# A change to a kernel

A Trainium2 kernel in raw Bass. Each change is traced through the code before it is run; then its result is given, and at the end why.

## The inputs

From the reference program:

~~~python
kernel_name = 'mk_hybrid_d1_jaxref_r8_9e6b59'
~~~

The reference program's inputs, by name, type and shape:

~~~text
L0_attn_a_x: float32 [8, 256, 256]
L0_attn_a_w_qkv: float32 [256, 768]
L0_attn_a_w_out: float32 [256, 256]
L0_attn_a_q_gain: float32 [16]
L0_attn_b_key: float32 [2, 256, 256]
L0_attn_b_value: float32 [2, 256, 256]
L0_attn_b_Wqkv: float32 [768, 256]
L0_attn_b_Wproj: float32 [256, 256]
L0_attn_b_bproj: float32 [256]
L0_ffn_router_w: float32 [256, 64]
L0_ffn_router_bias: float32 [64]
L0_ffn_wg: float32 [64, 256, 64]
L0_ffn_wu: float32 [64, 256, 64]
L0_ffn_wd: float32 [64, 64, 256]
L0_ffn_swg: float32 [2, 256, 256]
L0_ffn_swu: float32 [2, 256, 256]
L0_ffn_swd: float32 [2, 256, 256]
~~~

## The kernel

This version passes the check below. Parts that the changes do not touch are left out, as marked.

~~~python
from contextlib import ExitStack
import numpy as np
import concourse.bass as bass
from concourse import mybir
F32 = mybir.dt.float32
BF16 = mybir.dt.bfloat16
I32 = mybir.dt.int32
U32 = mybir.dt.uint32
ALU = mybir.AluOpType
ACT = mybir.ActivationFunctionType
AX = mybir.AxisListType
P = 128
B, S, D = 8, 256, 256
NT = B * S // P
TB = S // P
GT = 4
GROUPS = NT // GT
KC = D // P
H, HD = 16, 16
VW = 32
E, FF, K = 64, 64, 4
# ... lines 22 to 28 left out
EPS_LN, EPS_UNIT = 1e-5, 1e-6
# ... lines 30 to 36 left out
class Signal:
    def __init__(self, sem, per_run):
        self.sem, self.per_run = sem, per_run
# ... lines 40 to 56 stand in the diff
            return ctx.enter_context(nc.sbuf_tensor(name, shape, dt))
        def signal(name, per_run=0):
            return Signal(ctx.enter_context(nc.semaphore(name)), per_run)
        X = sb("X", [P, NT, D])
        stats = sb("stats", [P, NT, 6])
        mv = sb("mv", [P, NT, 2])
        ve = sb("ve", [P, NT])
        rstd = sb("rstd", [P, NT])
# ... lines 65 to 70 left out
        mhalf = sb("mhalf", [P, NT])
        xn = sb("xn", [P, TB, D])
        xt = sb("xt", [P, KC, S])
        ident = sb("ident", [P, P])
        cb = sb("cb", [P, 5 * P], BF16)
        identb, mask_s, mask_t, ltri, onesb = (cb[:, i * P:(i + 1) * P] for i in range(5))
# ... lines 77 to 86 stand in the diff
        wqk = [w[:, 0:1024].rearrange("p (c n) -> p c n", c=KC) for w in weights]
        wv = [w[:, 1024:1536].rearrange("p (c n) -> p c n", c=KC) for w in weights]
        wo = [w[:, 1536:2048].rearrange("p (c n) -> p c n", c=KC) for w in weights]
        bproj = sb("bproj", [P, D])
# ... lines 91 to 97 left out
        swd = sb("swd", [P, SC, D])
        oh = sb("oh", [P, NT, K, E], BF16)
# ... lines 100 to 102 left out
        big = sb("big", [P, 2 * NT * D])
        v_all = big[:, 0:NT * D].rearrange("p (i h d) -> p i h d", i=NT, h=H)
# ... lines 105 to 110 left out
        cload = arena[:, 0:5 * P]
        gu_slot = [arena[:, 2048 * i:2048 * i + 2048] for i in range(4)] + [weights[0][:, :]]
        down_slot = [arena[:, 8192 + 1024 * i:9216 + 1024 * i] for i in range(4)] + [tables[:, :]]
# ... lines 114 to 118 left out
        xpair = [big[:, 512 * i:512 * i + 512].rearrange("p (t d) -> p t d", t=2) for i in range(XRING)]
        gring = [spill[:, D * i:D * (i + 1)] for i in range(12)] + [tables[:, D * i:D * (i + 1)] for i in range(GRING - 12)]
# ... lines 121 to 131 stand in the diff
        ot = [tmp[:, 7168 + 256 * i:7424 + 256 * i] for i in range(2)]
        yrow = tmp[:, 7680:8192]
# ... lines 134 to 157 left out
        tiles = [tmp[:, 1792:1856], tmp[:, 1856:1920]]
# ... lines 159 to 177 left out
        zero = sb("zero", [P, D])
        ps = [ctx.enter_context(nc.psum_tensor(f"ps{i}", [P, 512], F32)) for i in range(8)]
        cload_in = signal("cload_in")
        consts_in, later_in, x_in = signal("consts_in"), signal("later_in"), [signal(f"x_in{q}") for q in range(4)]
# ... lines 182 to 194 stand in the diff
        vb_ready, vpad = signal("vb_ready", 8), signal("vpad", 1)
        s1_done, mx_ready, mT_done = signal("s1_done", 128), signal("mx_ready", 128), signal("mT_done", 16)
# ... lines 197 to 209 left out
        cum_ready, rp_ready = signal("cum_ready", GROUPS), signal("rp_ready", NT - GT)
        slot_ready, tef_ready, teT_done, te_ready = signal("slot_ready", 4), signal("tef_ready", 1), signal("teT_done", 1), signal("te_ready", 1)
        zeroed, scattered = signal("zeroed"), signal("scattered", 16 * NT * K)
# ... lines 213 to 220 left out
        y_zeroed = signal("y_zeroed")
        g_in = [signal(f"g_in{i}", 16 * NT * K // GRING) for i in range(GRING)]
# ... lines 223 to 230 stand in the diff
        for r in range(2):
            CONSTS += [(wqk[r], f"wqk{r}"), (wv[r], f"wv{r}"), (wo[r], f"wo{r}")]
        LATER = 16 * (len(CONSTS) - len(FIRST) - 1 + 6)
# ... lines 234 to 237 left out
        epsu = sb("epsu", [P, 1])[:, :]
        bias_added, stat_a = signal("bias_added"), signal("stat_a", 2 * B)
        yT1_done, yt1_ready, op1_done, x1_added = (signal(n) for n in ("yT1_done", "yt1_ready", "op1_done", "x1_added"))
        stat_b, settled = signal("stat_b"), signal("settled")
# ... lines 242 to 246 left out
        def barrier(e, name):
            barriers[name] = barriers.get(name, 0) + 1
            e.drain().then_inc(phase_end.sem, 1)
            e.wait_ge(phase_end.sem, 3 * barriers[name])
# ... lines 251 to 265 left out
                    e.dma_start(dn[FF * half:FF * half + FF, :, a, :], down[half, a]).then_inc(fixed_in[i].sem, 16)
        def score_bank(n):
# ... lines 268 to 280 stand in the diff
                             zero[:, :].rearrange("p (a d) -> p a d", a=1).broadcast_to([P, n, D])).then_inc(zeroed.sem, 16)
            for part in range(3):
                for half in range(2):
                    sp.dma_start(hot[KR + 8 * part:KR + 8 * part + 8, 8 * half:8 * half + 8], t["ident"][0:8, 0:8]).then_inc(later_in.sem, 16)
            sp.wait_ge(setup_done.sem, 2)
            for r in range(2):
                def store_parts(b):
                    sp.wait_ge(*p3_ready(r, b + 1))
                    dst = parts[b].rearrange("s q n -> (s q) n").rearrange("(d k h) n -> h d k n", d=HD, h=8)
                    for h8 in range(8):
                        sp.dma_start(dst[h8], pt[b % 2][HD * h8:HD * h8 + HD].rearrange("p s (c n) -> p (s c) n", c=4)
                                     ).then_inc(parts_stored[b % 2].sem, 16)
                def load_stack(b):
                    for side, dst in ((0, qs[b % 3]), (1, ks[b % 3])):
                        for n, term in enumerate(TERMS):
                            src = parts[b].rearrange("s q n -> (s q) n").rearrange("(d k h) n -> k d h n", d=HD, h=H)[term[side] * 2 + side]
# ... lines 297 to 331 left out
                if r == 0:
                    for b in range(B):
                        n = NTILE // B
                        sp.dma_start(yd.rearrange("(p a) d -> p a d", a=NTILE)[64:, b * n:b * n + n, :],
                                     zero[64:, :].rearrange("p (a d) -> p a d", a=1).broadcast_to([64, n, D])).then_inc(y_zeroed.sem, 16)
# ... lines 337 to 342 left out
            for i in range(0, NT, TB):
                sp.wait_ge(*g_used(1, (i + TB) * K))
                sp.dma_start(out_tiles[:, i:i + TB, :], X[:, i:i + TB, :]).then_inc(stored.sem, 16)
            sp.wait_ge(stored.sem, 16 * NT // TB)
        @block.gpsimd
# ... lines 348 to 360 stand in the diff
                    pool.tensor_copy(ks[i][KR:KM, :, :], hot[KR:KM, :].rearrange("p (h o) -> p h o", o=1).broadcast_to([KM - KR, H, S])
                                     ).then_inc(hot_ready.sem, 1)
# ... lines 363 to 365 left out
                else:
                    pool.wait_ge(*g_used(0, NT * K))
# ... lines 368 to 370 left out
                pool.wait_ge(*v_out(r, 8))
                pool.wait_ge(*p3_ready(r, B))
# ... lines 373 to 389 left out
                for s in range(B + 1):
# ... lines 391 to 396 left out
                    if s < B and r == 1:
                        xb = X[:, s * TB:s * TB + TB, :]
                        pool.wait_ge(*neg_spread(r, 2 * s + 1))
                        pool.tensor_tensor(xb, xb, bproj[:, :].rearrange("p (a d) -> p a d", a=1).broadcast_to([P, TB, D]),
                                           ALU.add).then_inc(bias_added.sem, 1)
                        pool.wait_ge(bias_added.sem, s + 1)
                    if s == 0:
                        for i in range(2):
# ... lines 405 to 412 stand in the diff
                pool.wait_ge(zeroed.sem, 16 * B)
                pool.wait_ge(*rn_ready(r, GT))
                pool.wait_ge(*rp_ready(r, NT - GT))
                for i in range(NT):
                    if i % 4 == 0:
                        pool.wait_ge(*slot_ready(r, i // 4 + 1))
                    for k in range(K):
                        pool.indirect_dma_start(xd[:, :], bass.IndirectOffsetOnAxis(ap=slot[:, i, k:k + 1], axis=0),
# ... lines 421 to 457 left out
        def _(pe):
# ... lines 459 to 468 left out
            def late_out(run, b):
                pe.wait_ge(*sg_ready(run, 2 * b + 2))
                pe.wait_ge(*sx_added(run, b))
                for tt in range(TB):
                    for ch in range(SC):
                        mm = pe.matmul(ps[6][:, tt * D:(tt + 1) * D], late_g[b - EARLY][:, ch, tt * P:(tt + 1) * P],
# ... lines 475 to 481 stand in the diff
                        pe.wait_ge(*xt_ready(r, s))
                        for tt in range(TB):
                            for c in range(KC):
# ... lines 485 to 498 stand in the diff
                            for j in range(2):
                                col = side * D + j * P
                                for c in range(KC):
# ... lines 502 to 530 stand in the diff
                    late_out(0, EARLY)
                    for b in range(B + 1):
                        project_step(b, b % 2, [b < B, b >= 1])
# ... lines 534 to 537 left out
                barrier(pe, "pe")
# ... lines 539 to 541 left out
                def scores(b, h):
# ... lines 543 to 547 left out
                    for tt in range(TB):
                        keys = (tt + 1) * P if causal(r) else S
                        at = tt * P if causal(r) else tt * S
# ... lines 551 to 612 left out
                for s in range(B + 2):
                    first, second, third = s < B, 1 <= s <= B, s >= 2
# ... lines 615 to 669 left out
                def logits(g):
# ... lines 671 to 674 left out
                    for a in range(GT):
                        at = a * E
# ... lines 677 to 680 left out
                def ranks(g):
# ... lines 682 to 684 left out
                    for a in range(GT):
                        at = ps[6][:, a * E:(a + 1) * E]
# ... lines 687 to 784 left out
        def _(act):
            def copy(dst, src):
                return act.activation(dst, src, ACT.Copy)
            act.wait_ge(x_in[3].sem, 16)
            for dst, name in CONSTS:
                if name not in FIRST:
                    act.dma_start(dst, t[name][:, 2048:] if name == "cload" else t[name]).then_inc((cload_in if name == "cload" else later_in).sem, 16)
            act.wait_ge(setup_done.sem, 3)
            def late_tanh(run, b, half):
                act.wait_ge(*gu_done(run, 2 * b + half + 1))
# ... lines 795 to 804 stand in the diff
                        act.wait_ge(*xT_done(r, s))
# ... lines 806 to 857 stand in the diff
                    for b in range(B + 1):
                        project_step(b, b % 2, [b < B, b >= 1])
                        if b < 2:
                            late_tanh(0, EARLY + 1, b)
                barrier(act, "act")
                def take_turned(b):
                    act.wait_ge(yT_done.sem, b + 1)
                    act.wait_ge(op_done.sem, b)
                    copy(yt, ps[6][:, :]).then_inc(yt_ready.sem, 1)
                def take_maxima(b, q):
                    act.wait_ge(*mT_done(r, b * 2 + q + 1))
                    act.wait_ge(*neg_spread(r, b * 2 + q - 1))
                    copy(negmax[KR:KM, q, :], ps[7][KR:KM, 0:S]).then_inc(neg_out.sem, 1)
# ... lines 871 to 880 left out
                for s in range(B + 2):
                    first, second, third = s < B, 1 <= s <= B, s >= 2
# ... lines 883 to 904 left out
                def exponents(g):
                    act.wait_ge(*nmx_ready(r, g + 1))
                    for a in range(GT):
                        at = a * E
# ... lines 909 to 957 left out
                if r == 1:
                    barrier(act, "act")
# ... lines 960 to 962 left out
        @block.vector
        def _(dve):
# ... lines 965 to 993 stand in the diff
                    dve.wait_ge(*g_in[i * TB * K + m](run, 16 * (b // 2 + 1) if isinstance(b, int) else (b - i + 2) * 8))
                    if k:
                        dve.wait_ge(*g_used(run, b * TB * K + (m - 1)))
                        settle()
                    at = bass.ds(b * TB + tt, 1)
                    xr = X[:, at, :].rearrange("p a d -> p (a d)")
                    dve.scalar_tensor_tensor(out=xr, in0=gring[i * TB * K + m], scalar=comb[:, at, k:k + 1].rearrange("p a o -> p (a o)"),
                                             in1=xr, op0=ALU.mult, op1=ALU.add).then_inc(g_used.sem, 1)
            def batch_norm(b):
                dve.wait_ge(*g_used(0, (b + 1) * TB * K))
                settle()
                for tt in range(TB):
                    dve.bn_stats(bstats[:, tt, :], X[:, bass.ds(b * TB + tt, 1), :].rearrange("p a d -> p (a d)")).then_inc(bstat_done.sem, 1)
# ... lines 1007 to 1027 left out
            def split_last(b):
                dve.wait_ge(*p2_ready(1, b + 1))
                dve.tensor_tensor(pt[b % 2][:, 2, :], res, pt[b % 2][:, 1, :], ALU.subtract).then_inc(p3_ready.sem, 1)
            def late_gate(run, b, half):
                dve.wait_ge(*sth_ready(run, 2 * b + half + 1))
                dve.scalar_tensor_tensor(out=late_th[half], in0=late_th[half], scalar=1.0, in1=ps[4][:, :],
                                         op0=ALU.add, op1=ALU.mult).then_inc(sga_ready.sem, 1)
                dve.wait_ge(*sga_ready(run, 2 * b + half + 1))
                settle()
                dve.scalar_tensor_tensor(out=late_g[b - EARLY][:, 2 * half:2 * half + 2, :].rearrange("p c n -> p (c n)"),
                                         in0=late_th[half], scalar=0.5, in1=ps[5][:, :],
                                         op0=ALU.mult, op1=ALU.mult).then_inc(sg_ready.sem, 1)
            def late_add(run, b):
                dve.wait_ge(*sd_done(run, b + 1))
                xb = X[:, b * TB:b * TB + TB, :]
# ... lines 1043 to 1089 stand in the diff
                        if b < B:
                            combine(0, b, b % 2, range(0, 2))
                        if b == 0:
# ... lines 1093 to 1163 left out
                for s in range(B + 2):
                    first, second, third = s < B, 1 <= s <= B, s >= 2
# ... lines 1166 to 1179 left out
                if r == 1:
                    dve.wait_ge(bias_added.sem, B)
                    for b in range(B + 1):
                        if b < B:
                            dve.wait_ge(op1_done.sem, b + 1)
                            xb = X[:, b * TB:b * TB + TB, :]
                            dve.tensor_tensor(xb, xb, ps[6 + b % 2][:, :].rearrange("p (t d) -> p t d", t=TB), ALU.add).then_inc(x1_added.sem, 1)
                        if b >= 1:
                            dve.wait_ge(x1_added.sem, b)
                            for i in range((b - 1) * TB, b * TB):
                                dve.bn_stats(stats[:, i, :], X[:, i, :]).then_inc(stat_a.sem, 1)
                barrier(dve, "dve")
                dve.wait_ge(*stat_a(r, 2 * B))
                for i in range(NT):
# ... lines 1194 to 1200 stand in the diff
                dve.memset(tiles[1], 0.0).then_inc(cum0.sem, 1)
                dve.tensor_scalar(old_at, iot[:, :], float(P), None, ALU.mult).then_inc(cum0.sem, 1)
# ... lines 1203 to 1307 left out
                def shared_gate(s):
                    for half in range(2):
                        lo, hi = half * 512, (half + 1) * 512
                        dve.wait_ge(*sth_ready(r, s * 2 + half + 1))
                        dve.scalar_tensor_tensor(out=sth[:, lo:hi], in0=sth[:, lo:hi], scalar=1.0, in1=ps[half][:, :],
                                                 op0=ALU.add, op1=ALU.mult).then_inc(sga_ready.sem, 1)
# ... lines 1314 to 1316 left out
                        dve.scalar_tensor_tensor(out=sg[s % 2][:, 2 * half:2 * half + 2, :].rearrange("p c n -> p (c n)"),
                                                 in0=sth[:, lo:hi], scalar=0.5, in1=ps[2 + half][:, :],
                                                 op0=ALU.mult, op1=ALU.mult).then_inc(sg_ready.sem, 1)
                def add_shared(s):
# ... lines 1321 to 1327 stand in the diff
                pick(0)
                place(0)
# ... lines 1330 to 1333 left out
                dve.wait_ge(*rp_ready(r, NT - GT))
# ... lines 1335 to 1394 left out
def constants():
    eye = np.eye(P, dtype=np.float32)
    cload = np.zeros((P, 2048 + 5 * P), np.float32)
    sel = cload[:, 0:2048].reshape(P, H, P)
    for part in range(3):
# ... lines 1400 to 1404 left out
    half = HD // 2
    rotm = np.zeros((P, P), np.float32)
# ... lines 1407 to 1410 left out
    cs = np.stack([np.cos(theta), np.sin(theta)]).astype(np.float32)
    cs = np.ascontiguousarray(cs[:, :, np.arange(P) % half].transpose(2, 0, 1))
    headsum = np.zeros((P, 32), np.float32)
    headsum[np.arange(P), np.arange(P) // HD] = 1.0
    headsel = np.zeros((P, 2 * KC, P), np.float32)
    for c in range(2 * KC):
        headsel[32 * c + np.arange(P) // HD, c, np.arange(P)] = 1.0
    return dict(cload=cload, ident=eye, rotm=rotm, cs=cs, headsum=headsum, headsel=headsel,
                iot=np.tile(np.arange(E, dtype=np.float32), (P, 1)), jcol=np.arange(P, dtype=np.float32)[:, None])
# ... lines 1420 to 1441 left out
def kernel(**inputs):
# ... lines 1443 to 1448 left out
    t["parts"] = nc.dram_tensor("parts", (B, 3, 2 * D, S), BF16, kind="Internal").ap()
# ... lines 1450 to 1454 left out
~~~

## The check

Each version is built for the chip and then run in the instruction-level simulator with its race detector on. The run must end, and the outputs must be finite and agree with the reference within bounds. A version can fail by a data race, a semaphore race, a deadlock, NaN or inf, wrong values, a read of memory that it has not written, or a refusal by the build. The simulator fills memory that was never written with NaN and refuses most reads of bytes that still belong to an earlier tile. The race detector takes semaphore waits and drains, with what follows from them, as order. Queue order serves between TensorE's matmuls and transposes, except in the row-tile case below; on another engine it does not order a compute instruction's write after an earlier compute instruction's read, whatever the distance. It also counts as data races, when nothing orders them, two engines on one PSUM bank and 32-partition quadrant, reads included; two matmuls from different row tiles of one tiling mode into one bank and quadrant; and two Pool instructions in which different Q7 cores both read or both write the same 16 partitions, the cores being counted from each operand's start partition. A wait on an engine's compute instruction covers its earlier compute instructions. Most reads of SBUF or PSUM bytes last written under another tensor's name are refused, padding included.

## Change 1, to the kernel above

~~~diff
--- before.py
+++ after.py
@@ -40,17 +40,6 @@
     def __call__(self, run, count):
         value = count + run * self.per_run
         return self.sem, (max(value, 0) if isinstance(value, int) else value)
-def pipeline(eng, items, depth, unroll, step):
-    first = 2 * depth
-    loops = (items - first) // unroll
-    flags = lambda s: [0 <= s - d < items for d in range(depth + 1)]
-    for s in range(first):
-        step(s, s % unroll, flags(s))
-    with eng.Fori(0, loops) as i:
-        for j in range(unroll):
-            step(i * unroll + (first + j), (first + j) % unroll, [True] * (depth + 1))
-    for s in range(first + loops * unroll, items + depth):
-        step(s, s % unroll, flags(s))
 def build(nc, t):
     with ExitStack() as ctx:
         def sb(name, shape, dt=F32):
@@ -77,10 +66,7 @@
         hot = sb("hot", [P, H])
         mparts = sb("mparts", [P, 2, TB, 24], BF16)
         negmax = sb("negmax", [P, 2, S], BF16)
-        rotm = sb("rotm", [P, P])
-        headsum = sb("headsum", [P, 32])
         tables = sb("tables", [P, 1024])
-        headsel = tables[:, 0:512].rearrange("p (c n) -> p c n", c=2 * KC)
         cs = tables[:, 512:1024].rearrange("p (a n) -> p a n", a=2)
         gain = sb("gain", [P, KC])
         weights = [sb(f"weights{r}", [P, 2048]) for r in range(2)]
@@ -121,11 +107,12 @@
         tmp = sb("tmp", [P, 8800])
         qr = [tmp[:, 0:1024], tmp[:, 1024:2048]]
         sq = tmp[:, 2048:3072]
-        nrm = tmp[:, 3072:3328]
-        rinv = tmp[:, 3328:3584]
-        qf = [tmp[:, 3584:4608], tmp[:, 4608:5632]]
+        ss, nrm, rinv = (tmp[:, 3072 + 64 * k:3136 + 64 * k] for k in range(3))
+        turned = [tmp[:, 3584:4096], tmp[:, 4096:4608]]
+        xts = [xt[:, :, :], tmp[:, 4608:5120].rearrange("p (c n) -> p c n", c=KC)]
         res = tmp[:, 5632:6656]
-        rt = tmp[:, 6656:7168]
+        cos4, sin4 = tmp[:, 7168:7680], tmp[:, 7680:8192]
+        xa = big[:, NT * D:].rearrange("p (i d) -> p i d", i=NT)
         pt = [arena[:, 8192 + 1536 * i:9728 + 1536 * i].bitcast(BF16).rearrange("p (s n) -> p s n", s=3) for i in range(2)]
         prob = [tmp[:, 512 * i:512 * i + 512] for i in range(8)]
         vb = [tmp[:, 4096 + 1024 * i:5120 + 1024 * i].rearrange("p (t h w) -> p t h w", t=TB, h=H) for i in range(3)]
@@ -182,13 +169,13 @@
         cast_done, setup_done = signal("cast_done"), signal("setup_done")
         phase_end = signal("phase_end")
         stat_done = signal("stat_done")
-        ve_ready, rstd_ready = signal("ve_ready", 2), signal("rstd_ready", 4)
+        ve_ready, rstd_ready = signal("ve_ready", 5), signal("rstd_ready", 6)
         xn_ready, xT_done, xt_ready = signal("xn_ready", 16), signal("xT_done", 8), signal("xt_ready", 8)
         qk_done, qk_raw = signal("qk_done", 16), signal("qk_raw", 16)
         v_done, v_out = signal("v_done", 8), signal("v_out", 8)
         sq_ready, ss_done, nrm_ready = signal("sq_ready"), signal("ss_done"), signal("nrm_ready")
-        rinv_ready, spread_done, qn_ready, rot_done = signal("rinv_ready"), signal("spread_done"), signal("qn_ready"), signal("rot_done")
-        rope_ready, qf_ready = signal("rope_ready"), signal("qf_ready")
+        rinv_ready, table_done, qn_ready, turn_done = signal("rinv_ready"), signal("table_done"), signal("qn_ready"), signal("turn_done")
+        rope_ready, table_ready = signal("rope_ready"), signal("table_ready")
         p1_ready, res_ready, p2_ready, p3_ready = (signal(n, 8) for n in ("p1_ready", "res_ready", "p2_ready", "p3_ready"))
         parts_stored = [signal(f"parts_stored{i}", 16 * 8 * B // 2) for i in range(2)]
         stack_in = [signal(f"stack_in{i}", 16 * len(TERMS) * 2 * (3 if i < 2 else 2)) for i in range(3)]
@@ -223,8 +210,8 @@
         g_used = signal("g_used", NT * K)
         bstat_done, baggr_done = signal("bstat_done"), signal("baggr_done")
         bve_ready, bsd_ready, brstd_ready, stored = signal("bve_ready"), signal("bsd_ready"), signal("brstd_ready"), signal("stored")
-        FIRST = ("ident", "rotm", "headsum", "headsel", "cs", "gain", "wqk0", "wv0")
-        CONSTS = [(cload, "cload"), (ident[:, :], "ident"), (rotm[:, :], "rotm"), (headsum[:, :], "headsum"), (headsel, "headsel"),
+        FIRST = ("ident", "cs", "gain", "wqk0", "wv0")
+        CONSTS = [(cload, "cload"), (ident[:, :], "ident"),
                   (cs, "cs"), (gain[:, :], "gain"), (bproj[:, :], "bproj"), (rw[:, :, :], "rw"),
                   (rb[:, :], "rb"), (iot[:, :], "iot"), (jcol[:, :], "jcol"), (swg[:, :, :], "swg"),
                   (swu[:, :, :], "swu"), (swd[:, :, :], "swd")]
@@ -268,13 +255,18 @@
             return ps[(0, 1, 5)[n % 3]]
         def causal(r):
             return r == 0
+        def raw_bank(b, tt):
+            return ps[((1, 2), (4, 6))[b % 2][tt]]
         @block.sync
         def _(sp):
-            for q in range(4):
+            def load_x(q):
                 sp.dma_start(X[:, q * NT // 4:(q + 1) * NT // 4, :], x_tiles[:, q * NT // 4:(q + 1) * NT // 4, :]).then_inc(x_in[q].sem, 16)
+            load_x(0)
             for dst, name in CONSTS:
                 if name in FIRST:
                     sp.dma_start(dst, t[name]).then_inc(consts_in.sem, 16)
+            for q in range(1, 4):
+                load_x(q)
             def clear_tiles(b):
                 n = NTILE // B
                 sp.dma_start(xd.rearrange("(p a) d -> p a d", a=NTILE)[:, bass.ds(b * n, n), :],
@@ -348,13 +340,20 @@
         def _(pool):
             pool.memset(mhalf[:, :], -0.5).then_inc(vpad.sem, 1)
             pool.wait_ge(vpad.sem, 1)
-            def rsqrt_variance(run, n):
-                pool.wait_ge(*ve_ready(run, n))
+            def rsqrt_variance(run):
+                pool.wait_ge(*ve_ready(run, 5 if run == 0 else 1))
                 for tiles in (slice(0, GT), slice(GT, NT)):
                     pool.tensor_tensor(rstd[:, tiles], ve[:, tiles], mhalf[:, tiles], ALU.pow).then_inc(rstd_ready.sem, 1)
             for r in range(2):
                 if r == 0:
-                    rsqrt_variance(r, 1)
+                    for q in range(4):
+                        tiles = slice(4 * q, 4 * q + 4)
+                        pool.wait_ge(*ve_ready(r, q + 1))
+                        pool.tensor_tensor(rstd[:, tiles], ve[:, tiles], mhalf[:, tiles], ALU.pow).then_inc(rstd_ready.sem, 1)
+                        pool.wait_ge(*rstd_ready(r, q + 1))
+                        for i in range(4 * q, 4 * q + 4):
+                            pool.tensor_scalar(xa[:, i, :], X[:, i, :], mv[:, i, 0:1], rstd[:, i:i + 1],
+                                               ALU.subtract, ALU.mult).then_inc(xn_ready.sem, 1)
                     pool.wait_ge(cload_in.sem, 16)
                     pool.tensor_copy(cb[:, :], cload).then_inc(cast_done.sem, 1)
                 def mark_heads(i):
@@ -405,8 +404,8 @@
                             pool.wait_ge(*parts_stored[i](r, 128 * B // 2))
                         mark_heads(2)
                 pool.wait_ge(*neg_spread(r, 2 * B))
-                rsqrt_variance(r, 2 - r)
-                pool.wait_ge(*rstd_ready(r, 2 * (2 - r)))
+                rsqrt_variance(r)
+                pool.wait_ge(*rstd_ready(r, 6 if r == 0 else 2))
                 for i in range(GT, NT):
                     pool.tensor_scalar(xn_all[:, i, :], X[:, i, :], mv[:, i, 0:1], rstd[:, i:i + 1],
                                        ALU.subtract, ALU.mult).then_inc(rp_ready.sem, 1)
@@ -475,7 +474,40 @@
                                        swd[:, ch, :], start=(ch == 0), stop=(ch == SC - 1))
                 mm.then_inc(sd_done.sem, 1)
             for r in range(2):
-                barrier(pe, "pe")
+                if r == 1:
+                    barrier(pe, "pe")
+                def turn_x(b):
+                    pe.wait_ge(*xn_ready(r, b * 2 + 2))
+                    pe.wait_ge(*xt_ready(r, b))
+                    for tt in range(TB):
+                        for c in range(KC):
+                            mm = pe.transpose(ps[0][:, c * S + tt * P:c * S + tt * P + P],
+                                              xa[:, b * TB + tt, c * P:(c + 1) * P], ident[:, :])
+                    mm.then_inc(xT_done.sem, 1)
+                def rows_qk(b):
+                    pe.wait_ge(*xt_ready(r, b + 1))
+                    pe.wait_ge(qn_ready.sem, 2 * max(b - 1, 0))
+                    for tt in range(TB):
+                        for c in range(KC):
+                            mm = pe.matmul(raw_bank(b, tt)[:, :], xts[b % 2][:, c, tt * P:(tt + 1) * P], wqk[r][:, c, :],
+                                           start=(c == 0), stop=(c == KC - 1))
+                        mm.then_inc(qk_done.sem, 1)
+                def rows_v(b):
+                    pe.wait_ge(*v_out(r, b))
+                    for tt in range(TB):
+                        for c in range(KC):
+                            mm = pe.matmul(ps[3][:, tt * D:(tt + 1) * D], xts[b % 2][:, c, tt * P:(tt + 1) * P],
+                                           wv[r][:, c, :], start=(c == 0), stop=(c == KC - 1))
+                    mm.then_inc(v_done.sem, 1)
+                def turn_qk(b):
+                    pe.wait_ge(rope_ready.sem, 4 * (b + 1))
+                    pe.wait_ge(*res_ready(r, b))
+                    for side in range(2):
+                        for c in range(KC):
+                            for tt in range(TB):
+                                at = tt * 512 + side * D + c * P
+                                mm = pe.transpose(ps[5 + 2 * side][:, c * S + tt * P:c * S + tt * P + P], qr[b % 2][:, at:at + P], ident[:, :])
+                    mm.then_inc(turn_done.sem, 1)
                 def project_step(s, i, has):
                     if has[0]:
                         pe.wait_ge(*xn_ready(r, s * 2 + 2))
@@ -485,14 +517,6 @@
                                 mm = pe.transpose(ps[0][:, c * S + tt * P:c * S + tt * P + P],
                                                   xn[:, tt, c * P:(c + 1) * P], ident[:, :])
                         mm.then_inc(xT_done.sem, 1)
-                    if has[1] and r == 0:
-                        pe.wait_ge(sq_ready.sem, s)
-                        pe.wait_ge(nrm_ready.sem, s - 1)
-                        for c in range(2 * KC):
-                            mm = pe.matmul(ps[4][32 * c:32 * c + 32, 0:S], headsum[:, :], sq[:, c * S:(c + 1) * S],
-                                           start=True, stop=True)
-                        mm.then_inc(ss_done.sem, 1)
-                    if has[0]:
                         pe.wait_ge(*xt_ready(r, s + 1))
                         for side in range(2):
                             pe.wait_ge(*qk_raw(r, s * 2))
@@ -502,29 +526,29 @@
                                     mm = pe.matmul(ps[1 + side][:, j * S:(j + 1) * S], wqk[r][:, c, col:col + P],
                                                    xt[:, c, :], start=(c == 0), stop=(c == KC - 1))
                             mm.then_inc(qk_done.sem, 1)
-                    if has[1] and r == 0:
-                        pe.wait_ge(rinv_ready.sem, s)
-                        pe.wait_ge(qn_ready.sem, (s - 1) * 3)
-                        for c in range(2 * KC):
-                            mm = pe.matmul(ps[5 + c // 2 * 2][:, c % 2 * S:c % 2 * S + S], headsel[:, c, :], rinv,
-                                           start=True, stop=True)
-                        mm.then_inc(spread_done.sem, 1)
-                    if has[0]:
                         pe.wait_ge(*v_out(r, s))
                         for tt in range(TB):
                             for c in range(KC):
                                 mm = pe.matmul(ps[3][:, tt * D:(tt + 1) * D], xt[:, c, tt * P:(tt + 1) * P],
                                                wv[r][:, c, :], start=(c == 0), stop=(c == KC - 1))
                         mm.then_inc(v_done.sem, 1)
-                    if has[1] and r == 0:
-                        pe.wait_ge(qn_ready.sem, s * 3)
-                        pe.wait_ge(rope_ready.sem, (s - 1) * 2)
-                        for side in range(2):
-                            mm = pe.matmul(ps[6][:, side * S:(side + 1) * S], rotm[:, :],
-                                           qf[1 - i][:, side * 512:side * 512 + S], start=True, stop=True)
-                        mm.then_inc(rot_done.sem, 1)
                 if r == 0:
-                    pipeline(pe, B, 2, 2, project_step)
+                    for a in range(2):
+                        for tt in range(TB):
+                            at = (a * TB + tt) * P
+                            mm = pe.transpose(ps[4][:, at:at + P], cs[:, a, tt * P:(tt + 1) * P], ident[:, :])
+                    mm.then_inc(table_done.sem, 1)
+                    turn_x(0)
+                    for s in range(B + 1):
+                        if s + 1 < B:
+                            turn_x(s + 1)
+                        if s == 1:
+                            pe.wait_ge(table_ready.sem, 6)
+                        if s < B:
+                            rows_qk(s)
+                            rows_v(s)
+                        if s >= 1:
+                            turn_qk(s - 1)
                 else:
                     late_in(0, EARLY, 0)
                     late_in(0, EARLY, 1)
@@ -795,10 +819,32 @@
                 act.wait_ge(*sg_ready(run, 2 * b + half - 1))
                 act.activation(late_th[half], ps[4][:, :], ACT.Tanh, scale=0.5).then_inc(sth_ready.sem, 1)
             for r in range(2):
-                barrier(act, "act")
+                if r == 1:
+                    barrier(act, "act")
+                def keep_x(b):
+                    act.wait_ge(*xT_done(r, b + 1))
+                    act.wait_ge(*v_done(r, max(b - 1, 0)))
+                    copy(xts[b % 2].rearrange("p c n -> p (c n)"), ps[0][:, :]).then_inc(xt_ready.sem, 1)
+                def square(b, tt):
+                    act.wait_ge(*qk_done(r, 2 * b + tt + 1))
+                    act.wait_ge(ss_done.sem, b)
+                    act.activation(sq[:, 512 * tt:512 * tt + 512], raw_bank(b, tt)[:, :], ACT.Square).then_inc(sq_ready.sem, 1)
+                def norms(b):
+                    act.wait_ge(ss_done.sem, b + 1)
+                    act.wait_ge(rinv_ready.sem, b)
+                    act.activation(nrm, ss, ACT.Sqrt, bias=epsu).then_inc(nrm_ready.sem, 1)
+                def gained_part(b):
+                    k = b % 2
+                    act.wait_ge(turn_done.sem, b + 1)
+                    act.wait_ge(*parts_stored[k](r, (b - k) * 64))
+                    for c in range(KC):
+                        act.activation(pt[k][:, 0, c * S:(c + 1) * S], ps[5][:, c * S:(c + 1) * S], ACT.Copy, scale=gain[:, c:c + 1])
+                    copy(pt[k][:, 0, 512:1024], ps[7][:, :]).then_inc(p1_ready.sem, 1)
+                def keep_v(b):
+                    act.wait_ge(*v_done(r, b + 1))
+                    copy(v_all[:, b * TB:b * TB + TB, :, :].rearrange("p t h d -> p (t h d)"), ps[3][:, :]).then_inc(v_out.sem, 1)
                 def project_step(s, i, has):
-                    last = 2 - r
-                    if has[0] and r == 1:
+                    if has[0]:
                         act.wait_ge(bve_ready.sem, s + 1)
                         act.activation(bsd[:, :], bve[:, :], ACT.Sqrt).then_inc(bsd_ready.sem, 1)
                         act.wait_ge(brstd_ready.sem, 2 * (s + 1))
@@ -806,52 +852,44 @@
                         for tt in range(TB):
                             act.activation(xn[:, tt, :], X[:, s * TB + tt, :], ACT.Identity, bias=bshift[:, tt:tt + 1],
                                            scale=brstd[:, tt:tt + 1]).then_inc(xn_ready.sem, 1)
-                    if has[0]:
                         act.wait_ge(*xT_done(r, s + 1))
                         act.wait_ge(*v_done(r, s))
                         copy(xt[:, :, :].rearrange("p c n -> p (c n)"), ps[0][:, :]).then_inc(xt_ready.sem, 1)
-                    if has[last] and r == 1:
+                    if has[1]:
                         second_part(s - 1, 1 - i)
-                    if has[1] and r == 0:
-                        act.wait_ge(rinv_ready.sem, s - 1)
-                        act.wait_ge(ss_done.sem, s)
-                        act.activation(nrm, ps[4][:, 0:S], ACT.Sqrt, bias=epsu).then_inc(nrm_ready.sem, 1)
-                    if has[last]:
-                        n = s - last
-                        k = i if r == 0 else 1 - i
-                    if has[last] and r == 0:
-                        act.wait_ge(qf_ready.sem, n + 1)
-                        first_part(n, k, qf[k])
-                    for side in range(2):
-                        if has[0]:
-                            if side == 0 and r == 0:
-                                act.wait_ge(qn_ready.sem, before(s, 3))
-                            elif side == 0:
-                                act.wait_ge(*res_ready(r, before(s, 1)))
+                    if has[0]:
+                        for side in range(2):
+                            if side == 0:
+                                act.wait_ge(*res_ready(r, max(s - 1, 0)))
                             act.wait_ge(*qk_done(r, s * 2 + side + 1))
                             act.activation(qr[i][:, side * 512:(side + 1) * 512], ps[1 + side][:, :], ACT.Copy,
-                                           scale=HD ** -0.5 if r == 1 and side == 0 else 1.0).then_inc(qk_raw.sem, 1)
-                        if has[last] and side == 0 and r == 0:
-                            second_part(n, k)
-                    if has[0]:
+                                           scale=HD ** -0.5 if side == 0 else 1.0).then_inc(qk_raw.sem, 1)
                         act.wait_ge(*qk_raw(r, s * 2 + 2))
-                        if r == 0:
-                            act.wait_ge(ss_done.sem, s)
-                            act.activation(sq, qr[i], ACT.Square).then_inc(sq_ready.sem, 1)
-                        else:
-                            first_part(s, i, qr[i])
-                        act.wait_ge(*v_done(r, s + 1))
-                        copy(v_all[:, bass.ds(s * TB, TB), :, :].rearrange("p t h d -> p (t h d)"), ps[3][:, :]).then_inc(v_out.sem, 1)
+                        first_part(s, i, qr[i])
+                        keep_v(s)
                 def first_part(n, k, src):
                     act.wait_ge(*parts_stored[k](r, (n - (k if not isinstance(n, int) else n % 2)) * 64))
                     copy(pt[k][:, 0, :], src).then_inc(p1_ready.sem, 1)
                 def second_part(n, k):
                     act.wait_ge(*res_ready(r, n + 1))
                     copy(pt[k][:, 1, :], res).then_inc(p2_ready.sem, 1)
-                def before(n, per):
-                    return max((n - 1) * per, 0) if isinstance(n, int) else (n - 1) * per
                 if r == 0:
-                    pipeline(act, B, 2, 2, project_step)
+                    act.wait_ge(consts_in.sem, 16 * len(FIRST))
+                    keep_x(0)
+                    for s in range(B + 2):
+                        if s >= 2:
+                            gained_part(s - 2)
+                        if 1 <= s <= B:
+                            norms(s - 1)
+                        if s + 1 < B:
+                            keep_x(s + 1)
+                        if s < B:
+                            square(s, 0)
+                        if s >= 2:
+                            second_part(s - 2, s % 2)
+                        if s < B:
+                            square(s, 1)
+                            keep_v(s)
                 else:
                     late_tanh(0, EARLY, 0)
                     late_tanh(0, EARLY, 1)
@@ -965,29 +1003,21 @@
             dve.memset(zero[:, :], 0.0).then_inc(setup_done.sem, 1)
             dve.memset(spill[:, :], 0.0).then_inc(setup_done.sem, 1)
             dve.memset(epsu, EPS_UNIT).then_inc(setup_done.sem, 1)
-            for i in range(NT):
-                if i % (NT // 4) == 0:
-                    dve.wait_ge(x_in[i // (NT // 4)].sem, 16)
-                dve.bn_stats(stats[:, i, :], X[:, i, :]).then_inc(stat_b.sem, 1)
-            dve.wait_ge(stat_b.sem, NT)
-            for i in range(NT):
-                dve.bn_aggr(mv[:, i, :], stats[:, i, :]).then_inc(stat_done.sem, 1)
-            dve.wait_ge(stat_done.sem, NT)
-            dve.wait_ge(consts_in.sem, 16 * len(FIRST))
+            for q in range(4):
+                dve.wait_ge(x_in[q].sem, 16)
+                quarter = range(4 * q, 4 * q + 4)
+                for i in quarter:
+                    dve.bn_stats(stats[:, i, :], X[:, i, :]).then_inc(stat_b.sem, 1)
+                dve.wait_ge(stat_b.sem, 4 * q + 4)
+                for i in quarter:
+                    dve.bn_aggr(mv[:, i, :], stats[:, i, :]).then_inc(stat_done.sem, 1)
+                dve.wait_ge(stat_done.sem, 4 * q + 4)
+                dve.tensor_scalar(ve[:, 4 * q:4 * q + 4], mv[:, 4 * q:4 * q + 4, 1], EPS_LN, None, ALU.add).then_inc(ve_ready.sem, 1)
             stat_at = NT
             def settle():
                 dve.sem_inc(settled.sem, 1)
-            def make_rstd(r, n):
+            def make_rstd():
                 dve.tensor_scalar(ve[:, :], mv[:, :, 1], EPS_LN, None, ALU.add).then_inc(ve_ready.sem, 1)
-            def wait_rstd(r, n, b):
-                if isinstance(b, int) and b < 2:
-                    dve.wait_ge(*rstd_ready(r, 2 * n - 1 + b))
-            def normalise(b, done):
-                for tt in range(TB):
-                    at = bass.ds(b * TB + tt, 1)
-                    dve.tensor_scalar(xn[:, tt, :], X[:, at, :].rearrange("p a d -> p (a d)"),
-                                      mv[:, at, 0:1].rearrange("p a o -> p (a o)"), rstd[:, at],
-                                      ALU.subtract, ALU.mult).then_inc(done.sem, 1)
             def combine(run, b, i, terms=range(TB * K)):
                 for m in terms:
                     k, tt = m // TB, m % TB
@@ -1043,47 +1073,70 @@
                 dve.tensor_tensor(xb, xb, ps[6][:, :].rearrange("p (t d) -> p t d", t=TB), ALU.add).then_inc(sx_added.sem, 1)
                 dve.wait_ge(*sx_added(run, b + 1))
             for r in range(2):
-                barrier(dve, "dve")
+                if r == 1:
+                    barrier(dve, "dve")
+                def rope_tables():
+                    dve.wait_ge(consts_in.sem, 16 * len(FIRST))
+                    dve.wait_ge(table_done.sem, 1)
+                    for tt in range(TB):
+                        dve.tensor_copy(cos4[:, tt * 2 * P:tt * 2 * P + 2 * P].rearrange("p (s n) -> p s n", s=2),
+                                        ps[4][:, tt * P:tt * P + P].rearrange("p (s n) -> p s n", s=1).broadcast_to([P, 2, P])).then_inc(table_ready.sem, 1)
+                        for half in range(2):
+                            dst = sin4[:, tt * 2 * P:tt * 2 * P + 2 * P].rearrange("p (s h w) -> p s h w", s=2, w=HD)[:, :, :, 8 * half:8 * half + 8]
+                            at = (TB + tt) * P
+                            src = ps[4][:, at:at + P].rearrange("p (s h w) -> p s h w", s=1, w=HD)[:, :, :, 8 * half:8 * half + 8]
+                            dve.tensor_scalar(dst, src.broadcast_to([P, 2, 8, 8]), 2.0 * half - 1.0, None, ALU.mult).then_inc(table_ready.sem, 1)
+                    dve.wait_ge(table_ready.sem, 6)
+                def head_sums(b):
+                    dve.wait_ge(sq_ready.sem, 2 * b + 2)
+                    dve.tensor_reduce(ss, sq.rearrange("p (a w) -> p a w", w=HD), AX.X, ALU.add).then_inc(ss_done.sem, 1)
+                def remainder(b):
+                    part = pt[b % 2][:, 0, :]
+                    dve.wait_ge(*p1_ready(r, b + 1))
+                    dve.wait_ge(*p2_ready(r, b))
+                    dve.wait_ge(*p3_ready(r, b))
+                    for c in range(KC):
+                        dve.scalar_tensor_tensor(out=res[:, c * S:(c + 1) * S], in0=ps[5][:, c * S:(c + 1) * S], scalar=gain[:, c:c + 1],
+                                                 in1=part[:, c * S:(c + 1) * S], op0=ALU.mult, op1=ALU.subtract)
+                    dve.tensor_tensor(res[:, 512:1024], ps[7][:, :], part[:, 512:1024], ALU.subtract).then_inc(res_ready.sem, 1)
+                def last_part(b):
+                    dve.wait_ge(*p2_ready(r, b + 1))
+                    dve.tensor_tensor(pt[b % 2][:, 2, :], res, pt[b % 2][:, 1, :], ALU.subtract).then_inc(p3_ready.sem, 1)
+                def unit_rows(b):
+                    q = qr[b % 2]
+                    dve.wait_ge(nrm_ready.sem, b + 1)
+                    dve.reciprocal(rinv, nrm).then_inc(rinv_ready.sem, 1)
+                    dve.wait_ge(rinv_ready.sem, b + 1)
+                    dve.wait_ge(turn_done.sem, max(b - 1, 0))
+                    for tt in range(TB):
+                        dve.tensor_tensor(q[:, tt * 512:tt * 512 + 512].rearrange("p (h w) -> p h w", w=HD),
+                                          raw_bank(b, tt)[:, :].rearrange("p (h w) -> p h w", w=HD),
+                                          rinv[:, 32 * tt:32 * tt + 32].rearrange("p (h o) -> p h o", o=1).broadcast_to([P, 32, HD]),
+                                          ALU.mult).then_inc(qn_ready.sem, 1)
+                    dve.wait_ge(qn_ready.sem, 2 * b + 2)
+                    rows = q.rearrange("p (a n) -> p a n", a=4)[:, :, 0:P]
+                    pairs = q.rearrange("p (a h g w) -> p a h g w", a=4, g=2, w=8)
+                    dve.tensor_tensor(turned[0].rearrange("p (a n) -> p a n", a=4), rows, cos4.rearrange("p (a n) -> p a n", a=4),
+                                      ALU.mult).then_inc(rope_ready.sem, 1)
+                    for half in range(2):
+                        dve.tensor_tensor(turned[1].rearrange("p (a h g w) -> p a h g w", a=4, g=2, w=8)[:, :, :, half, :],
+                                          pairs[:, :, 0:8, 1 - half, :],
+                                          sin4.rearrange("p (a h g w) -> p a h g w", a=4, g=2, w=8)[:, :, :, half, :],
+                                          ALU.mult).then_inc(rope_ready.sem, 1)
+                    dve.wait_ge(rope_ready.sem, 4 * b + 3)
+                    dve.tensor_tensor(rows, turned[0].rearrange("p (a n) -> p a n", a=4), turned[1].rearrange("p (a n) -> p a n", a=4),
+                                      ALU.add).then_inc(rope_ready.sem, 1)
                 if r == 0:
-                    make_rstd(r, 1)
-                def project_step(s, i, has):
-                    if has[0]:
-                        dve.wait_ge(*xT_done(r, s))
-                        wait_rstd(r, 1, s)
-                        normalise(s, xn_ready)
-                    if has[2]:
-                        roped = qf[i].rearrange("p (a n) -> p a n", a=2)[:, :, 0:S]
-                        cos = cs[:, 0:1, :].broadcast_to([P, 2, S])
-                        sin = cs[:, 1:2, :].broadcast_to([P, 2, S])
-                        rt2 = rt.rearrange("p (a n) -> p a n", a=2)
-                        dve.wait_ge(rot_done.sem, s - 1)
-                        dve.tensor_tensor(rt2, ps[6][:, :].rearrange("p (a n) -> p a n", a=2), sin, ALU.mult).then_inc(rope_ready.sem, 1)
-                        dve.tensor_tensor(roped, roped, cos, ALU.mult).then_inc(rope_ready.sem, 1)
-                        dve.wait_ge(rope_ready.sem, (s - 1) * 2)
-                        dve.tensor_tensor(roped, roped, rt2, ALU.add).then_inc(qf_ready.sem, 1)
-                    if has[1]:
-                        dve.wait_ge(nrm_ready.sem, s)
-                        dve.wait_ge(spread_done.sem, s - 1)
-                        dve.reciprocal(rinv, nrm).then_inc(rinv_ready.sem, 1)
-                    if has[2]:
-                        n = s - 2
-                        src, part = qf[i], pt[i]
-                        dve.wait_ge(*p1_ready(r, n + 1))
-                        dve.wait_ge(*p2_ready(r, n))
-                        dve.wait_ge(*p3_ready(r, n))
-                        dve.tensor_tensor(res, src, part[:, 0, :], ALU.subtract).then_inc(res_ready.sem, 1)
-                        dve.wait_ge(*p2_ready(r, n + 1))
-                        dve.tensor_tensor(part[:, 2, :], res, part[:, 1, :], ALU.subtract).then_inc(p3_ready.sem, 1)
-                    if has[1]:
-                        raw, q = qr[1 - i], qf[1 - i]
-                        dve.wait_ge(spread_done.sem, s)
-                        for c in range(KC):
-                            dve.scalar_tensor_tensor(out=q[:, c * S:(c + 1) * S], in0=raw[:, c * S:(c + 1) * S],
-                                                     scalar=gain[:, c:c + 1], in1=ps[5][:, c * S:(c + 1) * S],
-                                                     op0=ALU.mult, op1=ALU.mult).then_inc(qn_ready.sem, 1)
-                        dve.tensor_tensor(q[:, 512:1024], raw[:, 512:1024], ps[7][:, :], ALU.mult).then_inc(qn_ready.sem, 1)
-                if r == 0:
-                    pipeline(dve, B, 2, 2, project_step)
+                    rope_tables()
+                    for s in range(1, B + 2):
+                        if s <= B:
+                            head_sums(s - 1)
+                        if s >= 2:
+                            remainder(s - 2)
+                        if s <= B:
+                            unit_rows(s - 1)
+                        if s >= 2:
+                            last_part(s - 2)
                 else:
                     late_gate(0, EARLY, 0)
                     for b in range(B + 1):
@@ -1194,7 +1247,7 @@
                     dve.bn_aggr(mv[:, i, :], stats[:, i, :]).then_inc(stat_done.sem, 1)
                 stat_at += NT
                 dve.wait_ge(stat_done.sem, stat_at)
-                make_rstd(r, 2 - r)
+                make_rstd()
                 dve.memset(cum[0], 0.0).then_inc(cum0.sem, 1)
                 dve.memset(one64, 1.0).then_inc(cum0.sem, 1)
                 dve.memset(limit, float(P)).then_inc(cum0.sem, 1)
@@ -1321,7 +1374,7 @@
                     dve.wait_ge(*sd_done(r, s + 1))
                     xb = X[:, s * TB:s * TB + TB, :]
                     dve.tensor_tensor(xb, xb, ps[4][:, :].rearrange("p (t d) -> p t d", t=TB), ALU.add).then_inc(sx_added.sem, 1)
-                dve.wait_ge(*rstd_ready(r, 2 * (2 - r) - 1))
+                dve.wait_ge(*rstd_ready(r, 5 if r == 0 else 1))
                 for i in range(GT):
                     dve.tensor_scalar(xn_all[:, i, :], X[:, i, :], mv[:, i, 0:1], rstd[:, i:i + 1],
                                       ALU.subtract, ALU.mult).then_inc(rn_ready.sem, 1)
~~~

### Trace

1. Hunks in order.
 - `pipeline` removed.
 - `rotm`, `headsum`, `headsel` tiles removed; `cs` stays in `tables[:, 512:1024]`.
 - tmp: `ss,nrm,rinv` at 3072..3264, `turned` 3584..4608, `xts[1]` 4608..5120, `res` 5632..6656, `cos4,sin4` 7168..8192; `xa` = second half of `big`.
 - Signals: `ve_ready` 5 and `rstd_ready` 6 per run; `table_done`, `turn_done`, `table_ready`.
 - `FIRST` has 5 names; CONSTS loses three.
 - `raw_bank`: (1,2) even, (4,6) odd.
 - SP: x quarter 0, FIRST, then quarters 1..3.
 - Pool: per-quarter rstd and `xa` normalise.
 - PE, ACT, DVE: round 0 projection rewritten, round 0 barrier dropped on all three.
 - Tail: `make_rstd()`, `rstd_ready` counts.

2. Counts first. In run 0 `ve_ready` gets 4 quarter increments plus one from `make_rstd`, 5. `rsqrt_variance(0)` waits 5. In run 1 it waits 1+5=6, matching one more. `rstd_ready` run 0: 4+2=6; run 1: 6+2. DVE waits 5 or 6+1. These agree. `xn_ready` per run 16: Pool gives 16 in run 0. `xT_done`, `xt_ready`, `v_done`, `v_out`: 8 each. `qk_done`: rows_qk gives 2 per b, 16. `qk_raw` is declared 16 per run, yet run 0 no longer increments it.

3. Question: does run 1 wait for `qk_raw` values never reached? `pe.wait_ge(*qk_raw(r, s * 2))` stands in `project_step`, which only r == 1 calls now. `Signal.__call__` gives `count + run * self.per_run`, so at r=1, s=0 the value is 0+16=16. The declaration line `qk_done, qk_raw = signal("qk_done", 16), signal("qk_raw", 16)` is context, unchanged. Increments of `qk_raw` in run 0 came from ACT `project_step` at r=0: `act.activation(qr[i]...).then_inc(qk_raw.sem, 1)`, 16 in all. In the new ACT code `keep_x`, `square`, `norms`, `gained_part`, `second_part`, `keep_v` increment `xt_ready`, `sq_ready`, `nrm_ready`, `p1_ready`, `p2_ready`, `v_out`; none touches `qk_raw`. DVE's new functions give `table_ready`, `ss_done`, `res_ready`, `p3_ready`, `rinv_ready`, `qn_ready`, `rope_ready`. Pool gives `rstd_ready`, `xn_ready`.

4. Run 1, s=0, in order. PE transposes into `ps[0]`, ACT copies to `xt`, then PE waits `xt_ready` 8+1, then side 0 waits `qk_raw` >= 16 with the semaphore at 0. The increment of `qk_raw` at r=1 comes from ACT after `act.wait_ge(*qk_done(r, 1))`, i.e. 17, and `qk_done` is 16 until PE's first matmul group completes. PE waits on ACT and ACT on PE: a cycle. The only escapes would be an increment of `qk_raw` in lines left out. The diff shows the whole of the former run 0 producer inside the removed `project_step` branch; before the change the counts were 16 from this one line per run, and any further increment would have upset the exact value. So none is expected elsewhere.

5. Is it certain that run 0 reaches this point? Check the run 0 start for an earlier failure. SP's `consts_in` has 5 increments of 16; ACT waits `16 * len(FIRST)` = 80. `LATER = 16 * (len(CONSTS) - len(FIRST) - 1 + 6)`: the base CONSTS is 15 names now plus 6, 21; 21-5-1+6 = 21 increments; ACT's loads are 21-6=15 later ones plus 6 from SP, 21. Agrees.

6. PE reads `cs` and `ident` in the table transposes, and `wqk0`. Which wait covers them? The barrier formerly passed DVE's `consts_in` wait. The lines before PE's loop (459 to 468) are left out, so whether PE has its own `consts_in` wait is unseen. In the printed lines `table_done` follows transposes with no wait shown; the ACT and DVE lines do carry their own. Before the change the barrier ordered PE after DVE's `consts_in` wait, so an unseen wait would have been redundant; still it cannot be excluded. `turn_x` waits `xn_ready`, which depends on x alone, and `rows_qk` waits `xt_ready`, which ACT gives after its `consts_in` wait, so `wqk0` is covered. Only the table transposes are open.

7. Barrier count: `3 * barriers[name]` with a per-engine count; all three drop the round 0 one together, so the values still pair up.

8. PSUM banks in run 0. `turn_qk` writes 5 and 7; raw rows of b=1 use 4 and 6; the tables use bank 4, read by DVE before `table_ready` 6, and PE waits 6 at s == 1 before `rows_qk(1)`. `rows_qk(b)` waits `qn_ready` 2*(b-1), which covers `unit_rows(b-2)` on those banks; ACT's `square(b-2)` precedes it through `sq_ready`, `ss_done`, `nrm_ready`. Bank 0: `turn_x(b)` waits `xt_ready` b. `turn_qk(b)` waits `res_ready` b, after DVE's reads of 5 and 7; ACT's reads come before through `p1_ready`. These close.

9. `xts[b % 2]` overwrite: `keep_x(b)` waits `v_done` b-1, later than `rows_qk(b-2)` in PE order. `sq` overwrite waits `ss_done` b. `qr` overwrite waits `turn_done` b-1. `turned` is rewritten by DVE at b+1 after `rope_ready` 4b+3 covers the multiplies; the final ADD reads `turned` and the next b's first multiply writes it. `dve.wait_ge(*p1_ready(r, b))` in `remainder` follows `turn_done`, which follows `rope_ready` 4(b+1). Ordered.

10. Run 0 order for deadlock: at s, ACT `gained_part(s-2)` needs `turn_done` s-1, PE's turn at trip s-1, which needs `unit_rows(s-2)`, run at DVE trip s-1. `remainder(s-2)` precedes `unit_rows(s-1)`, and needs `p1_ready` from ACT before `norms(s-1)`. No cycle, so run 0 finishes.

11. Weighing. Step 4 is independent of schedule: run 1's first QK projection waits for 16 increments that run 0 no longer gives. Step 6 is a possible race resting on left-out lines, and would come earlier if real. On the printed lines the stop at `qk_raw` is forecast to be the failure, unless an unseen line feeds that semaphore.

Verdict before the run: it deadlocks (chance of passing: 4 in 100).

### Result

The version deadlocked.

~~~text
DeadlockException: Deadlock detected!
simulate(): machine quiescent with 42 timeline(s) still parked — deadlock:
  core 0 I-12063: parked on SemWait { wait: SyncWait { sync_type: semaphore, id: 117, ant_name: Some("qk_raw"), wait_mode: sem_ge_imm, wait_value: Some(16), wait_reg: None }, receive_overhead_ns: 29 }
  core 0 I-16911: parked on SemWait { wait: SyncWait { sync_type: semaphore, id: 116, ant_name: Some("qk_done"), wait_mode: sem_ge_imm, wait_value: Some(17), wait_reg: None }, receive_overhead_ns: 8 }
[cut]
~~~

## Trying a fix

Steps 3 and 4 found this fault. I-12063, the PE wait, is parked on `qk_raw` at 16, which is run 1's offset alone; I-16911, the ACT wait, is parked on `qk_done` at 17. The repair must count `qk_raw` from zero in run 1.

~~~diff
--- before.py
+++ after.py
@@ -172,5 +172,5 @@
         ve_ready, rstd_ready = signal("ve_ready", 5), signal("rstd_ready", 6)
         xn_ready, xT_done, xt_ready = signal("xn_ready", 16), signal("xT_done", 8), signal("xt_ready", 8)
-        qk_done, qk_raw = signal("qk_done", 16), signal("qk_raw", 16)
+        qk_done, qk_raw = signal("qk_done", 16), signal("qk_raw")
         v_done, v_out = signal("v_done", 8), signal("v_out", 8)
         sq_ready, ss_done, nrm_ready = signal("sq_ready"), signal("ss_done"), signal("nrm_ready")
~~~

With no offset, PE waits for 0, 2, up to 14 and ACT for 2 to 16, which run 1's own 16 copies supply. `qk_done` keeps its offset, since `rows_qk` still gives 16. The other per-run totals of step 2 agree. What remains is a fault in run 1 or later that the stop hid. A left-out user of `qk_raw` is unlikely. Chance of passing: 82 in 100.

The patched version passed the check.

The run confirms that dropping the offset cures the deadlock; it was not run on a chip. `qk_raw` starts run 1 at zero, so the waits still protect `ps[1]` and `ps[2]`. No overlap or part of the change is given up. The try names I-12063 "the PE wait" and I-16911 "the ACT wait"; the message names no engine, so both are readings of the code. That no left-out line uses the signal was a guess.

## Why change 1 failed

The deciding rule comes from the code: `Signal.__call__` adds `run * self.per_run`, so when the earlier runs increment less than the declared total, a later run's wait can ask for increments that never come. Before the change, run 0's ACT `project_step` gave 8 × 2 copies, whose increments met that offset in these untouched waits. A chip would hang too: the Trainium skill's page on debugging hangs lists unsatisfiable semaphore waits as a cause (not run).

The trace in hindsight. The forecast was right, and steps 3 and 4 decided it.

Step 5 is false: "the base CONSTS is 15 names now". It is 12, so 18 with the weights; 18-5-1+6 = 18, made of 12 ACT loads and 6 from SP, not 21 and 15. The two sides still agree.

Step 9 misquotes "`dve.wait_ge(*p1_ready(r, b))`"; the code has `b + 1`, which is what reaches `rope_ready` 4(b+1).

Step 6 says "Only the table transposes are open", yet `turn_x(0)` reads `ident` too. That step rested on left-out lines; the patched version leaves these accesses alone and passed, so the doubt is settled for the simulator. Step 4 also misplaces the former producer, which it puts "inside the removed `project_step` branch". The copy stood under `for side in range(2)` and `if has[0]`, code that both runs shared, and run 1 keeps it. Run 0 lost it because ACT no longer calls `pipeline(act, B, 2, 2, project_step)`. Step 4's expectation of no unseen producer was a guess. It fits the deadlock, in which the wait for 16 was never met.

To carry over. When one run of a loop is rewritten and stops incrementing a semaphore whose waits add a fixed count per run, recount that semaphore in the later run, even where its declaration and waits are untouched.
